# A change to a kernel

A Trainium2 kernel in raw Bass. Each change is traced through the code before it is run; then its result is given, and at the end why.

## The inputs

From the reference program:

~~~python
kernel_name = 'mk_gnn_preln_d1_gnn_r8_691f4c'
_drawn_inputs = setup_inputs
def setup_inputs(seed: int=0):
    np.random.seed(seed)
    _w = jnp.asarray
    def _rec_inputs():
        import jax
        import jax.numpy as jnp
        _gk = jax.random.key(seed)
        x = -0.0002117 + 1 * jax.random.normal(jax.random.fold_in(_gk, 1), (6250, 512), jnp.float32)
        src = jax.random.randint(jax.random.fold_in(_gk, 2), (100000,), 0, 6250, jnp.int32)
        dst = jax.random.randint(jax.random.fold_in(_gk, 3), (100000,), 0, 6250, jnp.int32)
        _o = jnp.argsort(dst, stable=True)
        src = src[_o]
        dst = dst[_o]
        return (x, src, dst)
    x, src, dst = _rec_inputs()
    def _L0_gnn_setup():
        import jax, jax.numpy as jnp
        import numpy as np
        N = 6250
        E = 50000
        D = 512
        L = 3
        INNER = (L + 1) * D
        EPS = 1e-05
        def _gcn_conv(x, W, b, src, dst):
            h = x @ W
            deg = jnp.zeros((N,), x.dtype).at[dst].add(1.0) + 1.0
            dinv = jax.lax.rsqrt(deg)
            norm = dinv[src] * dinv[dst]
            agg = jnp.zeros_like(h).at[dst].add(h[src] * norm[:, None])
            agg = agg + h * (dinv * dinv)[:, None]
            return agg + b
        key = jax.random.key(seed)
        ks = jax.random.split(key, 6)
        x = jax.random.normal(ks[0], (N, D), dtype=jnp.float32)
        edge_index = jax.random.randint(ks[1], (2, E), 0, N, dtype=jnp.int64)
        Ws = jax.random.normal(ks[2], (L, D, D), dtype=jnp.float32) / np.float32(np.sqrt(D))
        bs = jnp.zeros((L, D), jnp.float32)
        bn_gamma = jnp.ones((INNER,), jnp.float32)
        bn_beta = jnp.zeros((INNER,), jnp.float32)
        out_W = jax.random.normal(ks[3], (INNER, D), dtype=jnp.float32) / np.float32(np.sqrt(INNER))
        out_b = jnp.zeros((D,), jnp.float32)
        return {'x': x, 'edge_index': edge_index, 'Ws': Ws, 'bs': bs, 'bn_gamma': bn_gamma, 'bn_beta': bn_beta, 'out_W': out_W, 'out_b': out_b}
    _L0_gnn_all = _L0_gnn_setup()
    _L0_gnn_in = {k: v for k, v in _L0_gnn_all.items() if k in ('Ws', 'bs', 'bn_gamma', 'bn_beta', 'out_W', 'out_b')}
    del _L0_gnn_all
    return {'x': x, 'src': src, 'dst': dst, 'L0_gnn_Ws': _L0_gnn_in['Ws'], 'L0_gnn_bs': _L0_gnn_in['bs'], 'L0_gnn_bn_gamma': _L0_gnn_in['bn_gamma'], 'L0_gnn_bn_beta': _L0_gnn_in['bn_beta'], 'L0_gnn_out_W': _L0_gnn_in['out_W'], 'L0_gnn_out_b': _L0_gnn_in['out_b']}
def setup_inputs(seed=0):
    import zlib
    import numpy as np
    out = dict(_drawn_inputs(seed))
    spreads = {'L0_gnn_bs': (0.0, 0.1),
     'L0_gnn_bn_gamma': (1.0, 0.2),
     'L0_gnn_bn_beta': (0.0, 0.1),
     'L0_gnn_out_b': (0.0, 0.1)}
    factors = {}
    for name, (base, spread) in spreads.items():
        noise = np.random.default_rng([zlib.crc32(name.encode()), seed]).standard_normal(out[name].shape)
        drawn = base * np.exp(spread * noise) if base else spread * noise
        out[name] = jnp.asarray(drawn.astype(out[name].dtype))
    for name, factor in factors.items():
        out[name] = (out[name] * factor).astype(out[name].dtype)
    return out
~~~

## The kernel

This version passes the check below. Parts that the changes do not touch are left out, as marked.

~~~python
from contextlib import ExitStack
import concourse.bass as bass
from concourse import mybir
ALU = mybir.AluOpType
ACT = mybir.ActivationFunctionType
AX_X = mybir.AxisListType.X
F32 = mybir.dt.float32
F16 = mybir.dt.float16
BF16 = mybir.dt.bfloat16
I32 = mybir.dt.int32
def gnn_kernel(
    nc: bass.Bass,
# ... lines 13 to 22 left out
):
    P = 128
    N, D = x.shape
    (E,) = src.shape
    L = Ws.shape[0]
# ... lines 28 to 38 stand in the diff
    EC = E // EP
# ... lines 40 to 48 stand in the diff
        return nc.dram_tensor(name, shape, dt, kind="Internal").ap()
# ... lines 50 to 57 stand in the diff
    out_v = out.rearrange("(b p) n -> b p n", p=BN)
    with ExitStack() as ctx:
        def sb(name, shape, dt=F32, stack=ctx):
            return stack.enter_context(nc.sbuf_tensor(name, shape, dt))
        def pb(name, shape):
            return ctx.enter_context(nc.psum_tensor(name, shape, F32))
# ... lines 64 to 71 stand in the diff
        y_out = sb("y_out", [P, 2 * D])
        const_bc = sb("const_bc", [P, D])
        bnst = sb("bnst", [P, KC, NB * 6])
        dinv = sb("dinv", [P, NB])
        ident = sb("ident", [P, P])
        iota_l = sb("iota_l", [P, P])
        zeros = sb("zeros", [P, D], BF16)
        ones = sb("ones", [P, P])
        mv = sb("mv", [P, KC, 2])
        gb = sb("gb", [P, 2, PARTS * KC])
# ... lines 82 to 96 stand in the diff
            dst_f = gsb("dst_f", [EP, EC + 1])
            blk = gsb("blk", [EP, EC])
            tmp_e = gsb("tmp_e", [EP, EC])
            blk_h = gsb("blk_h", [EP, EC], BF16)
# ... lines 101 to 113 stand in the diff
            stage_src = gsb("stage_src", [EP, 1], I32)
            upper = gsb("upper", [EP, EP])
            with ExitStack() as counting:
                iota_lane = sb("iota_lane", [EP, BN, HCH], BF16, counting)
# ... lines 118 to 130 stand in the diff
        bias_bc = sb("bias_bc", [P, D])
        hT_in = sb("hT_in", [P, 2 * KC * BN])
        y_in = sb("y_in", [P, 2 * D])
        agg = pb("agg", [P, 2 * D])
        ps_u = pb("ps_u", [P, D])
        ps_z = pb("ps_z", [P, D])
        ps_t = pb("ps_t", [P, D])
        ps_y = pb("ps_y", [P, 2 * D])
# ... lines 139 to 148 left out
        rows_b_ready = sem("rows_b_ready")
        sort_scanned = sem("sort_scanned")
        sort_offset = sem("sort_offset")
        sort_chain = sem("sort_chain")
        sort_done = sem("sort_done")
# ... lines 154 to 175 stand in the diff
        uT_ready = sem("uT_ready")
        z_done = sem("z_done")
        z_ready = sem("z_ready")
        h_ready = sem("h_ready")
# ... lines 180 to 210 left out
        def pipeline(eng, iteration, lag, head=0):
            head = max(head, lag)
            for i in range(head):
                iteration(i)
            with eng.Fori(head, NB) as i:
# ... lines 216 to 223 stand in the diff
                         ).then_inc(edges_loaded, 16)
            sp.dma_start(dst_i[EP - 1:EP, 0:EC], bass.AP(dst.tensor, (EP - 1) * EC, [[EC, 1], [1, EC]])
                         ).then_inc(edges_loaded, 16)
            sp.dma_start(dst_i[EP - 1:EP, EC:EC + 1], bass.AP(dst.tensor, E - 1, [[1, 1], [1, 1]])
                         ).then_inc(edges_loaded, 16)
            sp.dma_start(src_i[:, :], src.rearrange("(p c) -> p c", p=EP)).then_inc(edges_loaded, 16)
            for n in range(NB // 7):
                sp.dma_start(hcur[:, n * 7 * D:(n + 1) * 7 * D].rearrange("p (b n) -> p b n", b=7),
                             bass.AP(x.tensor, n * 7 * BN * D, [[D, P], [BN * D, 7], [1, D]])
                             ).then_inc(x_loaded[n], 16)
            sp.dma_start(hcur[0:BN, (NB - 1) * D:NB * D], x_v[NB - 1]).then_inc(x_loaded[NB // 7], 16)
            for s_in, s_out in ((dst, edge_dst), (src, edge_src)):
                sp.dma_start(s_out[0:E, :].rearrange("(p c) o -> p (c o)", p=EP),
# ... lines 237 to 248 stand in the diff
            links = [0]
            def link(ins):
                links[0] += 1
                ins.then_inc(pool_chain, 1)
                pool.wait_ge(pool_chain, links[0])
            G = nc.gpsimd
            iota = dict(base=0, allow_small_or_imprecise_dtypes=True)
            link(G.memset(fill_i[:, 0, :], int(NO_NODE)))
# ... lines 257 to 262 stand in the diff
            link(G.memset(ones[:, :], 1.0))
            link(G.memset(ident[:, :], 0.0))
            G.affine_select(out=ident[:, :], in_=ident[:, :], compare_op=ALU.not_equal, fill=1.0,
                            base=0, pattern=[[-1, P]], channel_multiplier=1).then_inc(consts, 1)
# ... lines 267 to 273 stand in the diff
            pool.wait_ge(flag_ready, 1)
            pool.wait_ge(edges_copied, 4 * 16)
            with pool.If(pool.value_load(unsorted[0:1, 0:1], min_val=0, max_val=1) > 0):
                pool.wait_ge(sort_done, 1)
                with pool.Fori(0, EC) as c:
                    for n, (stage, col) in enumerate(((stage_pos, blk[:, bass.ds(c, 1)].bitcast(I32)),
                                                      (stage_dst, dst_i[:, bass.ds(c, 1)]),
                                                      (stage_src, src_i[:, bass.ds(c, 1)]))):
                        G.tensor_copy(stage[:, :], col).then_inc(staged, 1)
                        pool.wait_ge(staged, c * 3 + n + 1)
                    pool.sem_inc(slot_free, 1)
                    for s_out, staged_val in ((edge_dst, stage_dst), (edge_src, stage_src)):
                        nc.gpsimd.indirect_dma_start(
# ... lines 287 to 318 stand in the diff
            def link(ins):
                links[0] += 1
                ins.then_inc(chain, 1)
                dve.wait_ge(chain, links[0])
            V = nc.vector
            def refine(r, v, t):
                link(V.tensor_tensor(t, r, r, ALU.mult))
                link(V.tensor_tensor(t, t, v, ALU.mult))
                link(V.tensor_scalar(t, t, -0.5, 1.5, ALU.mult, ALU.add))
                link(V.tensor_tensor(r, r, t, ALU.mult))
# ... lines 329 to 332 left out
            link(V.tensor_scalar(tmp_e[:, :], dst_f[:, 0:EC], 1.0 / BN, -0.496, ALU.mult, ALU.add))
            link(V.tensor_scalar(blk[:, :], tmp_e[:, :], ROUND, ROUND, ALU.add, ALU.subtract))
            link(V.scalar_tensor_tensor(lane_h[:, :], blk[:, :], -float(BN), dst_f[:, 0:EC], ALU.mult, ALU.add))
            link(V.tensor_copy(blk_h[:, :], blk[:, :]))
            link(V.tensor_tensor(tmp_e[:, :], dst_f[:, 1:EC + 1], dst_f[:, 0:EC], ALU.is_lt))
            link(V.tensor_reduce(hist[:, NB:NB + 1], tmp_e[:, :], AX_X, ALU.add))
            with dve.Fori(0, NCH // 2) as pair:
                for n in range(2):
                    dve.wait_ge(eq_used, pair * 2 + n + 1)
                    at = (pair * 2 + n) * HCH
                    V.tensor_tensor(eq_blk[:, n, :, :],
                                    blk_h[:, bass.ds(at, HCH)].unsqueeze(1).to_broadcast([EP, NB, HCH]),
                                    iota_blk[:, :, :], ALU.is_equal)
                    V.tensor_tensor(eq_lane[:, n, :, :],
                                    lane_h[:, bass.ds(at, HCH)].unsqueeze(1).to_broadcast([EP, BN, HCH]),
                                    iota_lane[:, :, :], ALU.is_equal).then_inc(eq_ready, 1)
            dve.wait_ge(hist_done, 1)
# ... lines 350 to 356 stand in the diff
            link(V.tensor_tensor_scan(p_incl, ones[:, 0:NB], cnt[:, 0:NB], 0.0, ALU.mult, ALU.add))
            link(V.tensor_tensor(p_excl, p_incl, cnt[:, 0:NB], ALU.subtract))
            dve.wait_ge(flag_ready, 1)
            pos, scan = (wo_s[0:EP, :, :].rearrange("p c n -> p (c n)")[:, n * EC:(n + 1) * EC] for n in range(2))
            with dve.If(dve.value_load(unsorted[0:1, 0:1], min_val=0, max_val=1) > 0):
                V.memset(pos, 0.0).then_inc(sort_chain, 1)
                with dve.Fori(0, NB) as b:
                    dve.wait_ge(sort_chain, b * 5 + 1)
                    V.tensor_scalar(tmp_e[:, :], blk_h[:, :], iota_l[0:EP, bass.ds(b, 1)], None, ALU.is_equal
                                    ).then_inc(sort_chain, 1)
                    dve.wait_ge(sort_chain, b * 5 + 2)
                    V.tensor_tensor_scan(scan, tmp_e[:, :], tmp_e[:, :], 0.0, ALU.bypass, ALU.add
                                         ).then_inc(sort_scanned, 1)
                    dve.wait_ge(sort_offset, b + 1)
                    V.tensor_scalar(sort_off[:, 0:1], ps_z[0:EP, 0:1], p_excl[0:EP, bass.ds(b, 1)], -1.0,
                                    ALU.add, ALU.add).then_inc(sort_chain, 1)
                    dve.wait_ge(sort_chain, b * 5 + 3)
                    V.tensor_scalar(scan, scan, sort_off[:, 0:1], None, ALU.add).then_inc(sort_chain, 1)
                    dve.wait_ge(sort_chain, b * 5 + 4)
                    V.tensor_tensor(scan, scan, tmp_e[:, :], ALU.mult).then_inc(sort_chain, 1)
                    dve.wait_ge(sort_chain, b * 5 + 5)
# ... lines 378 to 407 stand in the diff
            link(V.reciprocal(dinv[0:BN, :], root))
            refine(dinv[0:BN, :], deg, newton)
            for n in range(NB // 7 + 1):
                dve.wait_ge(x_loaded[n], 16)
                for j in range(n * 7, min((n + 1) * 7, NB)):
                    last = V.bn_stats(ln_st[0:BN, j, :], hcur[0:BN, j * D:(j + 1) * D])
            link(last)
            for j in range(NB):
                last = V.bn_aggr(ln_mv[0:BN, j, :], ln_st[0:BN, j, :])
            link(last)
            mean, var = (ln_mv[0:BN, :, n] for n in range(2))
            v_eps, root, rstd, nbias, newton = (ln_r[0:BN, n, :] for n in range(5))
            V.tensor_scalar(v_eps, var, LN_EPS, None, ALU.add).then_inc(deg_ready, 1)
            dve.wait_ge(root_ready, 2)
# ... lines 422 to 439 stand in the diff
                wait(dve, rows_stored, (g - 1) * 16)
                wait(dve, hi_ready, g)
                hp = hcur[0:BN, bass.ds(j * D, D)]
                if l == 0:
                    V.tensor_scalar(hp, h_sb[0:BN, :], dinv[0:BN, bass.ds(j, 1)], 0.0, ALU.mult, ALU.max,
                                    accum_out=rowmax[0:BN, :]).then_inc(scale_steps, 2)
                else:
                    V.tensor_reduce(rowmax[0:BN, :], h_sb[0:BN, :], AX_X, ALU.max, apply_absolute_value=True
                                    ).then_inc(scale_steps, 1)
                    V.tensor_scalar(hp, h_sb[0:BN, :], dinv[0:BN, bass.ds(j, 1)], None, ALU.mult)
                    dve.wait_ge(scale_steps, g * 5 + 1)
                    V.tensor_scalar(rowmax[0:BN, :], rowmax[0:BN, :], dinv[0:BN, bass.ds(j, 1)], None, ALU.mult
                                    ).then_inc(scale_steps, 1)
                dve.wait_ge(scale_steps, g * 5 + 2)
                V.tensor_scalar(expo[0:BN, 0:1], rowmax[0:BN, :].bitcast(I32), 23, None,
                                ALU.logical_shift_right).then_inc(scale_steps, 1)
                dve.wait_ge(scale_steps, g * 5 + 3)
                V.tensor_scalar(expo[0:BN, 1:2], expo[0:BN, 0:1], 15.0, 14.0, ALU.max, ALU.subtract
                                ).then_inc(scale_steps, 1)
                dve.wait_ge(scale_steps, g * 5 + 4)
                V.tensor_scalar(expo[0:BN, 2:3], expo[0:BN, 1:2], -1.0, 254.0, ALU.mult, ALU.add
                                ).then_inc(scale_steps, 1)
                dve.wait_ge(scale_steps, g * 5 + 5)
                V.tensor_scalar(rowbuf[0:BN, :].bitcast(I32)[:, bass.ds((j & 1) * (ROW // 2) + SCALE_AT, 2)],
                                expo[0:BN, 1:3], 23, None, ALU.logical_shift_left).then_inc(hp_ready, 1)
            def low_part(l, j):
                g = l * NB + j
                dve.wait_ge(hi_ready, g + 1)
                half = (j & 1) * ROW
                c = rowbuf[0:BN, :].bitcast(F32)[:, bass.ds((j & 1) * (ROW // 2) + SCALE_AT + 1, 1)]
                V.scalar_tensor_tensor(rowbuf[0:BN, bass.ds(half + D, D)], hcur[0:BN, bass.ds(j * D, D)], c,
                                       rowbuf[0:BN, bass.ds(half, D)], ALU.mult, ALU.subtract
                                       ).then_inc(lo_ready, 1)
            def statistics(l, j):
                g = l * NB + j
                dve.wait_ge(hT_ready, g + 1)
                for c in range(KC):
                    last = V.bn_stats(bnst[:, c, bass.ds(j * 6, 6)], ps_t[:, c * BN:(c + 1) * BN])
                last.then_inc(stats_done, 1)
# ... lines 479 to 485 left out
            def scale_weights(k):
                v_eps, root, rstd, s, t, newton = (sc4[:, n, :] for n in range(6))
                dve.wait_ge(stats_done, (k + 1) * NB)
                for c in range(KC):
                    last = V.bn_aggr(mv[:, c, :], bnst[:, c, :])
                link(last)
                V.tensor_scalar(v_eps, mv[:, :, 1], BN_EPS, None, ALU.add).then_inc(bn_var, 1)
# ... lines 493 to 496 left out
                cols = slice(k * KC, (k + 1) * KC)
                link(V.tensor_tensor(s, rstd, gb[:, 0, cols], ALU.mult))
                link(V.tensor_tensor(t, mv[:, :, 0], s, ALU.mult))
                V.tensor_tensor(t, gb[:, 1, cols], t, ALU.subtract).then_inc(bn_shift, 1)
                dve.wait_ge(wo_loaded, (k + 1) * 16)
                if k:
                    dve.wait_ge(y_done, k * NB)
                for c in range(KC):
                    last = V.tensor_scalar(wo_s[:, c, :], wo[:, c, :], s[:, c:c + 1], None, ALU.mult)
                last.then_inc(ws_ready, 1)
# ... lines 507 to 521 stand in the diff
                        step_matrices(l, i)
                    if live(i - 1):
                        q = l * NB + i - 1
                        dve.wait_ge(agg_done, q + 1)
                        wait(dve, u_turned, q)
                        V.tensor_tensor(u_sb[0:BN, :], agg[0:BN, bass.ds(((i - 1) & 1) * D, D)],
                                        hcur[0:BN, bass.ds((i - 1) * D, D)], ALU.add).then_inc(u_ready, 1)
                    if live(i - 3) and l < L - 1:
                        scale_rows(l + 1, i - 3)
                    if live(i - 2):
# ... lines 532 to 539 left out
                        V.scalar_tensor_tensor(h_sb[0:BN, :], ps_z[0:BN, :], dinv[0:BN, bass.ds(j, 1)],
                                               bias_bc[0:BN, :], ALU.mult, ALU.add).then_inc(z_ready, 1)
                    if live(i - 3):
                        statistics(l + 1, i - 3)
                    if live(i - 1):
# ... lines 545 to 548 left out
                        half = ((i - 1) & 1) * D
                        V.tensor_tensor(y_out[0:BN, bass.ds(half, D)], ps_y[0:BN, bass.ds(half, D)], y_in[0:BN, bass.ds(half, D)],
                                        ALU.add).then_inc(y_ready, 1)
                    if live(i - 3) and l < L - 1:
                        low_part(l + 1, i - 3)
                return run
            for l in range(L):
                scale_weights(l)
                pipeline(dve, layer_round(l), 3)
            scale_weights(L)
            def last_pass(j):
                q = L * NB + j
                half = (j & 1) * D
                dve.wait_ge(y_done, q + 1)
                dve.wait_ge(y_loaded, q * 16 + 16)
                V.tensor_tensor(y_in[0:BN, bass.ds(half, D)], y_in[0:BN, bass.ds(half, D)], const_bc[0:BN, :],
                                ALU.add).then_inc(out_part, 1)
                dve.wait_ge(out_part, j + 1)
                dve.wait_ge(y_stored, q * 16 - 16)
                V.tensor_tensor(y_out[0:BN, bass.ds(half, D)], ps_y[0:BN, bass.ds(half, D)], y_in[0:BN, bass.ds(half, D)],
                                ALU.add).then_inc(y_ready, 1)
            pipeline(dve, last_pass, 0)
        @block.tensor
# ... lines 572 to 578 stand in the diff
                for n in range(2):
                    pe.wait_ge(eq_ready, pair * 2 + n + 1)
                    for t in range(HCH):
                        last = T.matmul(ps_c[0:BN, 0:NB], eq_lane[:, n, :, t], eq_blk[:, n, :, t],
                                        start=False, stop=False)
                    last.then_inc(eq_used, 1)
            T.matmul(ps_c[0:EP, 0:NB], zeros[:, 0:EP], zeros[:, 0:NB], start=False, stop=True
                     ).then_inc(hist_done, 1)
            pe.wait_ge(hist_copied, 1)
            T.matmul(ps_c[:, 64:64 + NB + 1], ones[0:EP, :], hist[:, :], start=True, stop=True
                     ).then_inc(cnt_done, 1)
            pe.wait_ge(flag_ready, 1)
            with pe.If(pe.value_load(unsorted[0:1, 0:1], min_val=0, max_val=1) > 0):
                scan_end = wo_s[0:EP, :, :].rearrange("p c n -> p (c n)")[:, 2 * EC - 1:2 * EC]
                with pe.Fori(0, NB) as b:
# ... lines 594 to 604 stand in the diff
                wait(pe, stats_done, g)
                wait(pe, hT_ready, g)
                for c in range(KC):
                    last = T.transpose(ps_t[:, c * BN:(c + 1) * BN], h_sb[0:BN, c * P:(c + 1) * P],
                                       ident[0:BN, 0:BN])
                last.then_inc(h_turned, 1)
            pipeline(pe, lambda i: turn_h(0, i), 0, 1)
            def const_row(k):
                pe.wait_ge(bn_shift, k + 1)
                pe.wait_ge(wo_loaded, (k + 1) * 16)
                for c in range(KC):
                    last = T.matmul(ps_c[0:BN, :], sc4[:, 4, c:c + 1].to_broadcast([P, BN]), wo[:, c, :],
                                    start=(c == 0), stop=(c == KC - 1))
                last.then_inc(const_done, 1)
                pe.wait_ge(ws_ready, k + 1)
            def layer_round(l):
                def run(i):
                    if live(i):
                        q = l * NB + i
                        bank = agg[:, bass.ds((i & 1) * D, D)]
# ... lines 625 to 640 stand in the diff
                        q = l * NB + i - 1
                        pe.wait_ge(u_ready, q + 1)
                        wait(pe, uT_ready, q)
                        for c in range(KC):
                            last = T.transpose(ps_u[:, c * BN:(c + 1) * BN], u_sb[0:BN, c * P:(c + 1) * P],
                                               ident[0:BN, 0:BN])
                        last.then_inc(u_turned, 1)
                    if live(i):
                        q = l * NB + i
                        half = i & 1
                        pe.wait_ge(hT_loaded, q * 16 + 16)
                        wait(pe, y_ready, q - 1)
                        for c in range(KC):
                            last = T.matmul(ps_y[0:BN, bass.ds(half * D, D)],
                                            hT_in[:, c * BN:(c + 1) * BN], wo_s[:, c, :],
                                            start=(c == 0), stop=(c == KC - 1))
                        last.then_inc(y_done, 1)
                    if live(i - 1):
# ... lines 659 to 663 left out
                        for c in range(KC):
                            last = T.matmul(ps_z[0:BN, :], uT_sb[:, c * BN:(c + 1) * BN], wl[:, c, :],
                                            start=(c == 0), stop=(c == KC - 1))
                        last.then_inc(z_done, 1)
# ... lines 668 to 670 left out
            for l in range(L):
                const_row(l)
                pipeline(pe, layer_round(l), 3)
            const_row(L)
            with pe.Fori(0, NB // 2) as m:
                for n in range(2):
                    pe.wait_ge(h3_ready, m * 2 + n + 1)
                    pe.wait_ge(y_ready, m * 2 + (L * NB + n - 1))
                    for c in range(KC):
                        at = (n * KC + c) * BN
                        last = T.matmul(ps_y[0:BN, n * D:(n + 1) * D], hT_in[:, at:at + BN], wo_s[:, c, :],
                                        start=(c == 0), stop=(c == KC - 1))
                    last.then_inc(y_done, 1)
        @block.scalar
        def _(act):
# ... lines 686 to 696 left out
            def high_part(l, j):
                g = l * NB + j
                half = (j & 1) * ROW
                act.wait_ge(hp_ready, g + 1)
                c = rowbuf[0:BN, :].bitcast(F32)[:, bass.ds((j & 1) * (ROW // 2) + SCALE_AT + 1, 1)]
                A.activation(rowbuf[0:BN, bass.ds(half, D)], hcur[0:BN, bass.ds(j * D, D)], ACT.Copy, scale=c
                             ).then_inc(hi_ready, 1)
            def store_rows(l, j):
# ... lines 705 to 707 left out
                act.dma_start(row_table[l % 2][bass.ds(j * P, P), :], rowbuf[:, bass.ds((j & 1) * ROW, ROW)]
                              ).then_inc(rows_stored, 16)
            def keep_hT(l, j):
                g = l * NB + j
                act.wait_ge(h_turned, g + 1)
                if l == L:
                    A.activation(hcur[:, bass.ds(j * D, KC * BN)], ps_t[:, 0:KC * BN], ACT.Copy
                                 ).then_inc(hT_ready, 1)
                    return
                half = (j & 1) * (KC * BN)
                wait(act, hT_stored, g * 16 - 16)
                A.activation(hT_out[:, bass.ds(half, KC * BN)], ps_t[:, 0:KC * BN], ACT.Copy
# ... lines 720 to 722 left out
                act.dma_start(hT_dram[l % 2][bass.ds(j, 1), :, :].rearrange("o p n -> (o p) n"),
                              hT_out[:, bass.ds(half, KC * BN)]).then_inc(hT_stored, 16)
# ... lines 725 to 737 left out
            def load_y(l, j):
# ... lines 739 to 741 left out
                at = bass.ds((j & 1) * D, D)
                if l == 0:
                    act.dma_start(y_in[0:BN, at], x_v[bass.ds(j, 1), :, :].rearrange("o p n -> (o p) n")
                                  ).then_inc(y_loaded, 16)
                else:
                    act.dma_start(y_in[:, at], y_dram[bass.ds(j, 1), :, :].rearrange("o p n -> (o p) n")
                                  ).then_inc(y_loaded, 16)
            def layer_start(l):
                if l < L:
# ... lines 751 to 759 left out
                if l < L:
# ... lines 761 to 763 left out
            def layer_round(l):
                def run(i):
                    if live(i):
                        q = l * NB + i
                        wait(act, y_done, q)
                        act.dma_start(hT_in[:, 0:KC * BN],
# ... lines 770 to 772 left out
                    if live(i - 3) and l < L - 1:
# ... lines 774 to 780 left out
                    if live(i - 1):
# ... lines 782 to 784 left out
                        A.activation(uT_sb[:, :], ps_u[:, 0:KC * BN], ACT.Copy).then_inc(uT_ready, 1)
                    if live(i - 3) and l < L - 1:
# ... lines 787 to 794 left out
            act.wait_ge(tables_ready, 1)
            for l in range(L):
                layer_start(l)
                pipeline(act, layer_round(l), 3)
            layer_start(L)
            def last_pass(i):
                if live(i):
                    load_y(L, i)
                    act.wait_ge(y_done, L * NB + i - 1)
                    A.activation(hT_in[:, bass.ds((i & 1) * (KC * BN), KC * BN)],
                                 hcur[:, bass.ds(i * D, KC * BN)], ACT.Copy).then_inc(h3_ready, 1)
                if live(i - 1):
                    q = L * NB + i - 1
# ... lines 808 to 811 left out
            act.wait_ge(hT_ready, (L + 1) * NB)
            pipeline(act, last_pass, 1)
            act.wait_ge(y_stored, (L + 1) * NB * 16)
# ... lines 815 to 817 left out
def kernel(**inputs):
# ... lines 819 to 828 left out
    for i, (shape, dtype) in enumerate(_OUTS):
# ... lines 830 to 835 left out
~~~

## The check

Each version is built for the chip and then run in the instruction-level simulator with its race detector on. The run must end, and the outputs must be finite and agree with the reference within bounds. A version can fail by a data race, a semaphore race, a deadlock, NaN or inf, wrong values, a read of memory that it has not written, or a refusal by the build. The simulator fills memory that was never written with NaN and refuses most reads of bytes that still belong to an earlier tile.

## Change 1, to the kernel above

~~~diff
--- before.py
+++ after.py
@@ -28,11 +28,14 @@
     KC = D // P
     BN = 125
     NB = N // BN
-    NT = -(-E // P)
     RING = 16
-    SRING = 8
-    STEPS = -(-(NT + NB - 1) // (2 * RING)) * 2 * RING
-    SC = -(-STEPS // P)
+    NT = -(-E // (P * RING)) * RING
+    UT = 2
+    NU = NT // UT
+    RU = RING // UT
+    SRING = 4
+    ROUNDS = NT // RING
+    TC = -(-NT // P)
     ROW = 2 * D + 16
     SCALE_AT = D
     EP = 125
@@ -40,9 +43,12 @@
     HCH = 16
     NCH = EC // HCH
     assert N == NB * BN and E == EP * EC and EC % (2 * HCH) == 0 and D == KC * P
-    assert KC * BN <= 512 and NB % 2 == 0 and STEPS <= SC * P
+    assert KC * BN <= 512 and NB % 2 == 0 and ROUNDS % 2 == 1 and TC * P <= 2 * D
     LN_EPS = BN_EPS = 1e-5
     ROUND = 12582912.0
+    FILL = TC * P * P - E
+    FP = 96
+    assert FILL % FP == 0
     NO_NODE = 100000.0 * 4
     PARTS = L + 1
     def dram(name, shape, dt):
@@ -50,8 +56,8 @@
     row_table = [dram(f"row_table{n}", (NB * P, ROW), F16) for n in range(2)]
     hT_dram = [dram(f"hT_dram{n}", (NB, P, KC * BN), F32) for n in range(2)]
     y_dram = dram("y_dram", (NB, P, D), F32)
-    edge_dst = dram("edge_dst", (NT * P, 1), I32)
-    edge_src = dram("edge_src", (NT * P, 1), I32)
+    edge_dst = dram("edge_dst", (TC * P * P, 1), I32)
+    edge_src = dram("edge_src", (TC * P * P, 1), I32)
     out_w_v = out_W.rearrange("(k c p) n -> k p c n", p=P, c=KC)
     w_v = Ws.rearrange("l (c p) n -> l p c n", p=P)
     x_v = x.rearrange("(b p) n -> b p n", p=BN)
@@ -64,8 +70,10 @@
         def sem(name):
             return ctx.enter_context(nc.semaphore(name))
         hcur = sb("hcur", [P, NB * D])
-        idx = sb("idx", [P, SC * P], I32)
-        dloc = sb("dloc", [P, SC * P])
+        idx = sb("idx", [P, TC * P], I32)
+        dst_t = sb("dst_t", [P, TC * P])
+        nodes = sb("nodes", [P, 2 * P])
+        first_node = sb("first_node", [P, NB])
         h_sb = sb("h_sb", [P, D])
         rowbuf = sb("rowbuf", [P, 2 * ROW], F16)
         hT_out = sb("hT_out", [P, 2 * KC * BN])
@@ -82,15 +90,16 @@
         sc4 = sb("sc4", [P, 6, KC])
         rowmax = sb("rowmax", [P, 1])
         expo = sb("expo", [P, 3], I32)
-        ends = sb("ends", [1, NB + 1], I32)
+        plan = sb("plan", [1, 3 * NB], I32)
+        need = sb("need", [1, NU], I32)
         idx_stage = sb("idx_stage", [P, 2 * RING], I32)
-        ln_mv = sb("ln_mv", [P, NB, 2])
         ln_r = sb("ln_r", [P, 5, NB])
         wo = sb("wo", [P, KC, D])
         wo_s = sb("wo_s", [P, KC, D])
         with ExitStack() as graph:
             def gsb(name, shape, dt=F32):
                 return sb(name, shape, dt, graph)
+            ln_mv = gsb("ln_mv", [P, NB, 2])
             ln_st = gsb("ln_st", [P, NB, 6])
             dst_i = gsb("dst_i", [EP, EC + 1], I32)
             src_i = gsb("src_i", [EP, EC], I32)
@@ -101,13 +110,13 @@
             lane_h = gsb("lane_h", [EP, EC], BF16)
             hist = gsb("hist", [EP, NB + 1])
             cnt = gsb("cnt", [P, NB + 1])
-            rows_b = gsb("rows_b", [P, 8, NB])
-            cmp3 = gsb("cmp3", [P, SC, NB])
-            p_of = gsb("p_of", [P, SC])
-            step_b = gsb("step_b", [P, 4, SC])
-            tile_of = gsb("tile_of", [P, SC], I32)
+            rows_b = gsb("rows_b", [P, 6, NB])
+            diag = gsb("diag", [NB, NB])
+            blk_cols = gsb("blk_cols", [NB, 2])
+            iota_u = gsb("iota_u", [NB, NU])
+            used = gsb("used", [NB, NU])
             unsorted = gsb("unsorted", [1, 1], I32)
-            fill_i = gsb("fill_i", [1, 2, NT * P - E], I32)
+            fill_i = gsb("fill_i", [FP, 2, FILL // FP], I32)
             sort_off = gsb("sort_off", [EP, 2])
             stage_pos = gsb("stage_pos", [EP, 1], I32)
             stage_dst = gsb("stage_dst", [EP, 1], I32)
@@ -118,13 +127,13 @@
                 iota_blk = sb("iota_blk", [EP, NB, HCH], BF16, counting)
                 eq_lane = sb("eq_lane", [EP, 2, BN, HCH], BF16, counting)
                 eq_blk = sb("eq_blk", [EP, 2, NB, HCH], BF16, counting)
-            tile_dst = gsb("tile_dst", [P, SC, P], I32)
-            tile_src = gsb("tile_src", [P, SC, P], I32)
-            step_dst = gsb("step_dst", [P, SC, P])
-            step_src = gsb("step_src", [P, SC, P])
-            step_q = gsb("step_q", [P, SC, P])
+            tile_dst = gsb("tile_dst", [P, TC, P], I32)
+            tile_src = gsb("tile_src", [P, TC, P], I32)
+            turn_dst = gsb("turn_dst", [P, TC, P])
+            turn_src = gsb("turn_src", [P, TC, P])
+            turn_q = gsb("turn_q", [P, TC, P])
         ring = sb("ring", [P, RING * ROW], F16)
-        smat = sb("smat", [P, SRING * P], BF16)
+        smat = sb("smat", [P, SRING * UT * P], BF16)
         u_sb = sb("u_sb", [P, D])
         uT_sb = sb("uT_sb", [P, KC * BN])
         wl = sb("wl", [P, KC, D])
@@ -154,22 +163,24 @@
         pool_chain = sem("pool_chain")
         staged = sem("staged")
         scattered = sem("scattered")
-        tiles_known = sem("tiles_known")
-        tiles_fetched = [sem(f"tiles_fetched{n}") for n in range(2)]
-        steps_made = sem("steps_made")
-        steps_turned = sem("steps_turned")
+        tiles_loaded = sem("tiles_loaded")
+        turns_ready = sem("turns_ready")
+        turned = sem("turned")
+        used_ready = sem("used_ready")
+        need_done = sem("need_done")
         tables_ready = sem("tables_ready")
         deg_ready = sem("deg_ready")
         root_ready = sem("root_ready")
         chain = sem("chain")
         x_loaded = [sem(f"x_loaded{n}") for n in range(NB // 7 + 1)]
         ln_ready = sem("ln_ready")
+        nodes_ready = sem("nodes_ready")
         idx_ready = sem("idx_ready")
         gathered = [sem(f"gathered{n}") for n in range(RING)]
         slot_free = sem("slot_free")
         landed = sem("landed")
-        s_ready = sem("s_ready")
-        steps_done = sem("steps_done")
+        s_ready = [sem(f"s_ready{n}") for n in range(L)]
+        steps_done = [sem(f"steps_done{n}") for n in range(L)]
         agg_done = sem("agg_done")
         u_ready = sem("u_ready")
         u_turned = sem("u_turned")
@@ -216,8 +227,6 @@
                 iteration(i)
             for i in range(NB, NB + lag):
                 iteration(i)
-        def blk_cols(t, j, width=D, used=D):
-            return t[:, bass.ds(j * width, used)]
         @block.sync
         def _(sp):
             sp.dma_start(dst_i[0:EP - 1, :], bass.AP(dst.tensor, 0, [[EC, EP - 1], [1, EC + 1]])
@@ -237,12 +246,12 @@
                              s_in.rearrange("(p c) -> p c", p=EP)).then_inc(edges_copied, 16)
             sp.wait_ge(consts, 1)
             for n, s_out in enumerate((edge_dst, edge_src)):
-                sp.dma_start(s_out[E:NT * P, :].rearrange("(a c) o -> a (c o)", a=1), fill_i[:, n, :]
+                sp.dma_start(s_out[E:TC * P * P, :].rearrange("(a c) o -> a (c o)", a=FP), fill_i[:, n, :]
                              ).then_inc(edges_copied, 16)
             for l in range(L):
-                with sp.Fori(0, STEPS // RING) as r:
+                with sp.Fori(0, ROUNDS) as r:
                     for n in range(RING):
-                        sp.wait_ge(gathered[n], r * 16 + 16 * (l * (STEPS // RING) + 1))
+                        sp.wait_ge(gathered[n], r * 16 + 16 * (l * ROUNDS + 1))
                         sp.sem_inc(landed, 1)
         @block.gpsimd
         def _(pool):
@@ -257,6 +266,7 @@
             G.memset(fill_i[:, 1, :], 0).then_inc(consts, 1)
             pool.wait_ge(consts, 1)
             link(G.iota(iota_l[:, :], [[1, P]], channel_multiplier=0, **iota))
+            link(G.iota(first_node[:, :], [[BN, NB]], channel_multiplier=0, **iota))
             link(G.iota(iota_lane[:, :, :], [[1, BN], [0, HCH]], channel_multiplier=0, **iota))
             link(G.iota(iota_blk[:, :, :], [[1, NB], [0, HCH]], channel_multiplier=0, **iota))
             link(G.memset(zeros[:, :], 0.0))
@@ -267,7 +277,7 @@
             pool.wait_ge(consts, 2)
             link(G.affine_select(out=upper[:, :], in_=ones[0:EP, 0:EP], compare_op=ALU.is_gt, fill=0.0,
                                  base=0, pattern=[[1, EP]], channel_multiplier=-1))
-            link(G.iota(p_of[:, :], [[P, SC]], channel_multiplier=1, **iota))
+            link(G.iota(iota_u[:, :], [[1, NU]], channel_multiplier=0, **iota))
             link(G.memset(rowbuf[:, :], 0.0))
             G.memset(y_out[:, :], 0.0).then_inc(consts, 1)
             pool.wait_ge(consts, 3)
@@ -287,32 +297,33 @@
                             out=s_out, out_offset=bass.IndirectOffsetOnAxis(ap=stage_pos[:, :], axis=0),
                             in_=staged_val[:, :], in_offset=None).then_inc(scattered, 16)
                     pool.wait_ge(scattered, c * 32 + 32)
-            pool.wait_ge(tiles_known, 1)
-            for n, (table, fetched) in enumerate(((edge_dst, tile_dst), (edge_src, tile_src))):
-                for c in range(SC):
-                    nc.gpsimd.indirect_dma_start(
-                        out=fetched[:, c, :], out_offset=None, in_=table.rearrange("(t p) o -> t (p o)", p=P),
-                        in_offset=bass.IndirectOffsetOnAxis(ap=tile_of[:, c:c + 1], axis=0)
-                    ).then_inc(tiles_fetched[n], 16)
+            for table, tile in ((edge_dst, tile_dst), (edge_src, tile_src)):
+                pool.dma_start(tile[:, :, :], table.rearrange("(c t p) o -> t c (p o)", t=P, c=TC)
+                               ).then_inc(tiles_loaded, 16)
+            def gather_round(l, r, m, steps_wait):
+                G.tensor_copy(idx_stage[:, m * RING:(m + 1) * RING], idx[:, bass.ds(r * RING, RING)]
+                              ).then_inc(idx_ready, 1)
+                pool.wait_ge(idx_ready, r + (l * ROUNDS + 1))
+                for n in range(RING):
+                    if steps_wait and n % UT == 0:
+                        steps = pool.value_load(need[0:1, bass.ds(r * RU + (n // UT - RU), 1)],
+                                                min_val=1, max_val=NU + NB + SRING)
+                        pool.wait_ge(steps_done[l], steps)
+                        pool.sem_inc(slot_free, 1)
+                    G.indirect_dma_start(
+                        out=ring[:, n * ROW:(n + 1) * ROW], out_offset=None, in_=row_table[l % 2],
+                        in_offset=bass.IndirectOffsetOnAxis(
+                            ap=idx_stage[:, m * RING + n:m * RING + n + 1], axis=0)
+                    ).then_inc(gathered[n], 16)
             pool.wait_ge(tables_ready, 1)
             for l in range(L):
                 pool.wait_ge(rows_stored, 16 * NB * (l + 1))
-                with pool.Fori(0, STEPS // (2 * RING)) as two:
-                    for m in range(2):
-                        first = two * (2 * RING) + (l * STEPS + m * RING)
-                        pool.wait_ge(steps_done, first + 1)
-                        pool.sem_inc(slot_free, 1)
-                        G.tensor_copy(idx_stage[:, m * RING:(m + 1) * RING],
-                                      idx[:, bass.ds(two * (2 * RING) + m * RING, RING)]).then_inc(idx_ready, 1)
-                        pool.wait_ge(idx_ready, two * 2 + (l * (STEPS // RING) + m + 1))
-                        for n in range(RING):
-                            pool.wait_ge(steps_done, first + n + 1)
-                            pool.sem_inc(slot_free, 1)
-                            G.indirect_dma_start(
-                                out=ring[:, n * ROW:(n + 1) * ROW], out_offset=None, in_=row_table[l % 2],
-                                in_offset=bass.IndirectOffsetOnAxis(
-                                    ap=idx_stage[:, m * RING + n:m * RING + n + 1], axis=0)
-                            ).then_inc(gathered[n], 16)
+                if l:
+                    pool.wait_ge(landed, l * NT)
+                gather_round(l, 0, 0, False)
+                with pool.Fori(0, ROUNDS // 2) as two:
+                    for m in (1, 2):
+                        gather_round(l, two * 2 + m, m % 2, True)
         @block.vector
         def _(dve):
             links = [0]
@@ -350,7 +361,7 @@
             link(V.tensor_copy(hist[:, 0:NB], ps_c[0:EP, 0:NB]))
             V.tensor_scalar(dinv[0:BN, :], hist[:, 0:NB], 1.0, None, ALU.add).then_inc(deg_ready, 1)
             V.tensor_copy(cnt[0:1, 0:1], hist[0:1, 0:1]).then_inc(hist_copied, 1)
-            p_incl, p_excl, t_first, t_end, n_steps, e_incl, shift, spare = (rows_b[:, n, :] for n in range(8))
+            p_incl, p_excl, u_first, u_end, n_steps, shift = (rows_b[:, n, :] for n in range(6))
             dve.wait_ge(cnt_done, 1)
             link(V.tensor_copy(cnt[:, :], ps_c[:, 64:64 + NB + 1]))
             V.tensor_scalar(unsorted[0:1, 0:1], cnt[0:1, NB:NB + 1], 1.0, None, ALU.min).then_inc(flag_ready, 1)
@@ -378,30 +389,24 @@
                     V.tensor_tensor(pos, pos, scan, ALU.add).then_inc(sort_chain, 1)
                 dve.wait_ge(sort_chain, NB * 5 + 1)
                 V.tensor_copy(blk[:, :].bitcast(I32), pos).then_inc(sort_done, 1)
-            link(V.tensor_scalar(t_first, p_excl, 1.0 / P, -0.498, ALU.mult, ALU.add))
-            link(V.tensor_scalar(t_first, t_first, ROUND, ROUND, ALU.add, ALU.subtract))
-            link(V.tensor_scalar(t_end, p_incl, 1.0 / P, 0.498, ALU.mult, ALU.add))
-            link(V.tensor_scalar(t_end, t_end, ROUND, ROUND, ALU.add, ALU.subtract))
-            link(V.tensor_tensor(n_steps, t_end, t_first, ALU.subtract))
+            half = 0.5 - 0.5 / (UT * P)
+            link(V.tensor_scalar(u_first, p_excl, 1.0 / (UT * P), -half, ALU.mult, ALU.add))
+            link(V.tensor_scalar(u_first, u_first, ROUND, ROUND, ALU.add, ALU.subtract))
+            link(V.tensor_scalar(u_end, p_incl, 1.0 / (UT * P), half, ALU.mult, ALU.add))
+            link(V.tensor_scalar(u_end, u_end, ROUND, ROUND, ALU.add, ALU.subtract))
+            link(V.tensor_tensor(n_steps, u_end, u_first, ALU.subtract))
             link(V.tensor_scalar(n_steps, n_steps, 1.0, None, ALU.max))
-            link(V.tensor_tensor_scan(e_incl, ones[:, 0:NB], n_steps, 0.0, ALU.mult, ALU.add))
-            link(V.tensor_tensor(shift, e_incl, n_steps, ALU.subtract))
-            link(V.tensor_tensor(shift, shift, t_first, ALU.subtract))
-            link(V.memset(ends[:, :], 0))
-            link(V.tensor_copy(ends[0:1, 1:NB], e_incl[0:1, 0:NB - 1]))
-            link(V.memset(ends[:, NB:NB + 1], STEPS))
-            b_of, sh_of, t_of, b_first = (step_b[:, n, :] for n in range(4))
-            link(V.tensor_tensor(cmp3[:, :, :], e_incl.unsqueeze(1).to_broadcast([P, SC, NB]),
-                                 p_of[:, :].unsqueeze(2).to_broadcast([P, SC, NB]), ALU.is_le))
-            link(V.tensor_reduce(b_of, cmp3[:, :, :], AX_X, ALU.add))
-            link(V.tensor_tensor(cmp3[:, :, :], iota_l[:, 0:NB].unsqueeze(1).to_broadcast([P, SC, NB]),
-                                 b_of.unsqueeze(2).to_broadcast([P, SC, NB]), ALU.is_equal))
-            link(V.tensor_tensor(cmp3[:, :, :], cmp3[:, :, :], shift.unsqueeze(1).to_broadcast([P, SC, NB]),
-                                 ALU.mult))
-            link(V.tensor_reduce(sh_of, cmp3[:, :, :], AX_X, ALU.add))
-            link(V.tensor_tensor(t_of, p_of[:, :], sh_of, ALU.subtract))
-            link(V.tensor_scalar(b_first, b_of, float(BN), None, ALU.mult))
-            V.tensor_scalar(tile_of[:, :], t_of, float(NT - 1), None, ALU.min).then_inc(tiles_known, 1)
+            link(V.tensor_tensor(u_end, u_first, n_steps, ALU.add))
+            link(V.tensor_tensor_scan(shift, ones[:, 0:NB], n_steps, 0.0, ALU.mult, ALU.add))
+            link(V.tensor_tensor(shift, shift, u_end, ALU.subtract))
+            for n, row in enumerate((u_first, u_end, shift)):
+                link(V.tensor_copy(plan[0:1, n * NB:(n + 1) * NB], row[0:1, :]))
+            for n, row in enumerate((u_first, n_steps)):
+                link(V.tensor_tensor(diag[:, :], row[0:NB, :], ident[0:NB, 0:NB], ALU.mult))
+                link(V.tensor_reduce(blk_cols[:, n:n + 1], diag[:, :], AX_X, ALU.add))
+            link(V.tensor_scalar(used[:, :], iota_u[:, :], blk_cols[:, 0:1], -1.0, ALU.subtract, ALU.subtract))
+            V.tensor_scalar(used[:, :], used[:, :], 0.0, blk_cols[:, 1:2], ALU.max, ALU.min
+                            ).then_inc(used_ready, 1)
             dve.wait_ge(root_ready, 1)
             deg, root, newton = (ln_r[0:BN, n, :] for n in range(3))
             link(V.tensor_copy(deg, dinv[0:BN, :]))
@@ -422,18 +427,18 @@
             link(V.reciprocal(rstd, root))
             refine(rstd, v_eps, newton)
             V.scalar_tensor_tensor(nbias, mean, -1.0, rstd, ALU.mult, ALU.mult).then_inc(ln_ready, 1)
-            dve.wait_ge(tiles_fetched[0], SC * 16)
-            for c in range(SC):
-                V.tensor_scalar(step_dst[:, c, :], tile_dst[:, c, :], b_first[:, c:c + 1], None, ALU.subtract)
-            dve.wait_ge(tiles_fetched[1], SC * 16)
-            link(V.tensor_copy(step_src[:, :, :], tile_src[:, :, :]))
-            link(V.tensor_scalar(step_q[:, :, :], step_src[:, :, :], 1.0 / BN, -0.496, ALU.mult, ALU.add))
-            link(V.tensor_scalar(step_q[:, :, :], step_q[:, :, :], ROUND, ROUND, ALU.add, ALU.subtract))
-            V.scalar_tensor_tensor(step_src[:, :, :], step_q[:, :, :], float(P - BN), step_src[:, :, :],
-                                   ALU.mult, ALU.add).then_inc(steps_made, 1)
-            dve.wait_ge(steps_turned, 1)
-            V.tensor_copy(dloc[:, :], agg[:, 0:SC * P])
-            V.tensor_copy(idx[:, :], ps_y[:, 0:SC * P]).then_inc(tables_ready, 1)
+            dve.wait_ge(tiles_loaded, 2 * 16)
+            V.tensor_copy(turn_dst[:, :, :], tile_dst[:, :, :])
+            link(V.tensor_copy(turn_src[:, :, :], tile_src[:, :, :]))
+            link(V.tensor_scalar(turn_q[:, :, :], turn_src[:, :, :], 1.0 / BN, -0.496, ALU.mult, ALU.add))
+            link(V.tensor_scalar(turn_q[:, :, :], turn_q[:, :, :], ROUND, ROUND, ALU.add, ALU.subtract))
+            V.scalar_tensor_tensor(turn_src[:, :, :], turn_q[:, :, :], float(P - BN), turn_src[:, :, :],
+                                   ALU.mult, ALU.add).then_inc(turns_ready, 1)
+            dve.wait_ge(turned, 1)
+            V.tensor_copy(dst_t[:, :], agg[:, 0:TC * P])
+            V.tensor_copy(idx[:, :], ps_y[:, 0:TC * P])
+            dve.wait_ge(need_done, 1)
+            V.tensor_scalar(need[:, :], ps_z[0:1, 0:NU], float(SRING), None, ALU.add).then_inc(tables_ready, 1)
             def scale_rows(l, j):
                 g = l * NB + j
                 dve.wait_ge(h_ready, g + 1)
@@ -507,15 +512,24 @@
                 dve.wait_ge(const_done, k + 1)
                 link(V.tensor_tensor(const_bc[0:BN, :], const_bc[0:BN, :], ps_c[0:BN, :], ALU.add))
             def step_matrices(l, j):
-                lo = dve.value_load(ends[0:1, bass.ds(j, 1)], min_val=0, max_val=STEPS - 1)
-                hi = dve.value_load(ends[0:1, bass.ds(j + 1, 1)], min_val=1, max_val=STEPS)
-                with dve.Fori(lo, hi) as p:
-                    dve.wait_ge(landed, p + (l * STEPS + 1))
-                    dve.wait_ge(steps_done, p + (l * STEPS + 1 + RING - SRING))
-                    V.tensor_scalar(smat[:, bass.ds((p & (SRING - 1)) * P, P)], iota_l[:, :],
-                                    dloc[:, bass.ds(p, 1)],
-                                    ring[:, :].bitcast(F32)[:, bass.ds((p & (RING - 1)) * (ROW // 2) + SCALE_AT, 1)],
-                                    ALU.is_equal, ALU.mult).then_inc(s_ready, 1)
+                block_nodes = nodes[:, bass.ds((j & 1) * P, P)]
+                V.tensor_scalar(block_nodes, iota_l[:, :], first_node[:, bass.ds(j, 1)], None, ALU.add
+                                ).then_inc(nodes_ready, 1)
+                dve.wait_ge(nodes_ready, j + (l * NB + 1))
+                first = dve.value_load(plan[0:1, bass.ds(j, 1)], min_val=0, max_val=NU - 1)
+                end = dve.value_load(plan[0:1, bass.ds(j + NB, 1)], min_val=1, max_val=NU)
+                shift = dve.value_load(plan[0:1, bass.ds(j + 2 * NB, 1)], min_val=0, max_val=NB)
+                with dve.Fori(first, end) as u:
+                    p = u + shift
+                    dve.wait_ge(landed, u * UT + (l * NT + UT))
+                    dve.wait_ge(steps_done[l], p + 1)
+                    for t in range(UT):
+                        at = (u & (RU - 1)) * (UT * ROW // 2) + (t * ROW // 2 + SCALE_AT)
+                        last = V.tensor_scalar(smat[:, bass.ds((p & (SRING - 1)) * (UT * P) + t * P, P)],
+                                               block_nodes, dst_t[:, bass.ds(u * UT + t, 1)],
+                                               ring[:, :].bitcast(F32)[:, bass.ds(at, 1)],
+                                               ALU.is_equal, ALU.mult)
+                    last.then_inc(s_ready[l], 1)
             def layer_round(l):
                 def run(i):
                     if live(i):
@@ -572,7 +586,8 @@
         def _(pe):
             T = nc.tensor
             pe.sem_inc(eq_used, 2)
-            pe.sem_inc(steps_done, RING)
+            for l in range(L):
+                pe.sem_inc(steps_done[l], SRING)
             pe.wait_ge(consts, 3)
             T.matmul(ps_c[0:EP, 0:NB], zeros[:, 0:EP], zeros[:, 0:NB], start=True, stop=False)
             with pe.Fori(0, NCH // 2) as pair:
@@ -594,11 +609,13 @@
                     pe.wait_ge(sort_scanned, b + 1)
                     T.matmul(ps_z[0:EP, 0:1], upper[:, :], scan_end, start=True, stop=True
                              ).then_inc(sort_offset, 1)
-            pe.wait_ge(steps_made, 1)
-            for out_ps, step in ((agg, step_dst), (ps_y, step_src)):
-                for c in range(SC):
-                    last = T.transpose(out_ps[:, c * P:(c + 1) * P], step[:, c, :], ident[:, :])
-            last.then_inc(steps_turned, 1)
+            pe.wait_ge(used_ready, 1)
+            T.matmul(ps_z[0:1, 0:NU], ones[0:NB, 0:1], used[:, :], start=True, stop=True).then_inc(need_done, 1)
+            pe.wait_ge(turns_ready, 1)
+            for out_ps, turn in ((agg, turn_dst), (ps_y, turn_src)):
+                for c in range(TC):
+                    last = T.transpose(out_ps[:, c * P:(c + 1) * P], turn[:, c, :], ident[:, :])
+            last.then_inc(turned, 1)
             def turn_h(l, j):
                 g = l * NB + j
                 pe.wait_ge(h_ready, g + 1)
@@ -625,16 +642,19 @@
                         wait(pe, u_ready, q - 1)
                         if l == 0 and isinstance(i, int) and i == 0:
                             pe.wait_ge(tables_ready, 1)
-                        lo = pe.value_load(ends[0:1, bass.ds(i, 1)], min_val=0, max_val=STEPS - 1)
-                        hi = pe.value_load(ends[0:1, bass.ds(i + 1, 1)], min_val=1, max_val=STEPS)
+                        first = pe.value_load(plan[0:1, bass.ds(i, 1)], min_val=0, max_val=NU - 1)
+                        end = pe.value_load(plan[0:1, bass.ds(i + NB, 1)], min_val=1, max_val=NU)
+                        shift = pe.value_load(plan[0:1, bass.ds(i + 2 * NB, 1)], min_val=0, max_val=NB)
                         T.matmul(bank, zeros[:, 0:P], zeros[:, :], start=True, stop=False)
-                        with pe.Fori(lo, hi) as p:
-                            s = smat[:, bass.ds((p & (SRING - 1)) * P, P)]
-                            pe.wait_ge(s_ready, p + (l * STEPS + 1))
-                            T.matmul(bank, s, ring[:, bass.ds((p & (RING - 1)) * ROW, D)],
-                                     start=False, stop=False)
-                            T.matmul(bank, s, ring[:, bass.ds((p & (RING - 1)) * ROW + D, D)],
-                                     start=False, stop=False).then_inc(steps_done, 1)
+                        with pe.Fori(first, end) as u:
+                            p = u + shift
+                            pe.wait_ge(s_ready[l], p + 1)
+                            for t in range(UT):
+                                s = smat[:, bass.ds((p & (SRING - 1)) * (UT * P) + t * P, P)]
+                                for part in range(2):
+                                    at = (u & (RU - 1)) * (UT * ROW) + (t * ROW + part * D)
+                                    last = T.matmul(bank, s, ring[:, bass.ds(at, D)], start=False, stop=False)
+                            last.then_inc(steps_done[l], 1)
                         T.matmul(bank, zeros[:, 0:P], zeros[:, :], start=False, stop=True
                                  ).then_inc(agg_done, 1)
                     if live(i - 1):
~~~

### Trace

1. Hunks, in order.
- Constants: E=100000, NB=50, NT=49*16=784, UT=2, NU=392, RU=8, SRING=4, ROUNDS=49, TC=7, FILL=114688-100000=14688=96*153.
- `edge_dst`/`edge_src` grow to 114688 rows.
- SBUF: `dst_t` replaces `dloc`; `nodes`, `first_node`, `plan` and `need` are new; `ln_mv` moves into the graph stack; `diag`, `blk_cols`, `iota_u`, `used` and `turn_*` replace the step tables.
- Semaphores: five new setup ones, `nodes_ready`, and per-layer `s_ready[l]`, `steps_done[l]`.
- SP: fill on 96 partitions; `landed` loop of 49 rounds.
- Pool: plain tile loads; `gather_round` with a loaded threshold.
- DVE: unit planning, `need`, and a new `step_matrices`.
- PE: `need` matmul in `ps_z`, transposes into `agg`/`ps_y`, unit loop.

2. Asserts: 800%32=0, 49 odd, 896<=1024, 14688%96=0. All hold.

3. Space. Persistent bytes per partition: hcur 102400, idx and dst_t 7168, nodes 1024, first_node 200, h_sb 2048, rowbuf 4160, hT_out 4000, y_out 4096, const_bc 2048, bnst 4800, dinv 200, ident+iota_l+ones 1536, zeros 1024, mv+gb+sc4+rowmax+expo 272, plan 600, need 1568, idx_stage 128, ln_r 1000, wo+wo_s 16384: 154656. The late set is ring 33280, smat 2048, u_sb 2048, uT_sb 2000, wl 8192, bias_bc 2048, hT_in 4000, y_in 4096: 57712. Total 212368 against about 212,800, so about 400 remain. Padding to 32 bytes adds 144; padding to 64 adds about 500. The first fits, narrowly. The graph set is 27508 plus 17920, below 57712.

4. Does the tile load overwrite live counting buffers? `tile_dst` shares bytes with `iota_lane` and `eq_lane`, and the `tiles_known` wait is gone. Pool still has `pool.wait_ge(flag_ready, 1)`. DVE raises it after `hist_done` and `cnt_done`, so the PE reads and DVE accesses of those buffers are over. `edges_copied, 4 * 16` orders the DRAM side, and inside the If every scatter is waited. This closes.

5. Is `ln_mv` read after the graph bytes are reused? The printed reads are `v_eps` and `nbias`, both before `ln_ready`, and late buffers are used after `tables_ready`. ACT's normalisation lines are left out; `rstd` and `nbias` sit in persistent `ln_r`.

6. New constants: `first_node` and `iota_u` are linked on Pool before `consts` reaches 3. PE waits for 3 before its histogram and DVE waits for `hist_done`. Both are written before the first DVE read.

7. Unit plan. half=0.498046875. For p_excl=256k+255, the rounded argument is k+0.498, giving k. For p_incl=256k+1 it is k+0.502, giving k+1; for 256k it gives k. The fractions are exact in fp32. `shift` = inclusive sum minus u_end, so p=u+shift runs from the exclusive sum. Block 0 has shift 0; the last has at most 49. `first`<=390 and `end`<=391 lie within the declared ranges.

8. `need`. `diag` moves row values to partitions 0..49. Each `used` entry is clamp(u-u_first+1, 0, n_steps), and the ones matmul sums 50 partitions into 392 columns, inside one bank. Result: the number of steps on units up to u, plus 4. For u=0 it is at least 5; the total stays under 446. `ps_z` is free: the sort branch precedes `used_ready` on DVE, and the later z matmuls follow `tables_ready`.

9. Is `idx` safe when the increment now sits on the `need` instruction? The Trainium skill (VectorE) says a same-engine read-after-write is not protected by the drain, but these are reads by Pool. Its TensorE and PSUM pages give ScalarE/VectorE queues as strict FIFO, and the signal is on a later DVE instruction. DVE's own reads of `dst_t` come after `landed`, which descends from `tables_ready` through Pool and SP. That chain orders them.

10. Data shape. Tile index c*128+t sits on partition t, and the transposes put edge p on partition p, column c*128+t. `dst_t[:, u*2+t]` is therefore tile 2u+t, and `idx` columns agree. Fill destinations are 400000, matching no node. `nodes` lanes 125..127 match the next block, but only `agg[0:BN]` is read.

11. Ring, hand run. Unit u uses slots 2(u&7) and +1, F16 offset (u&7)*2080+t*1040, F32 scale offset (u&7)*1040+t*520+512. Round 1, n=0 loads `need[0]`; n=14 loads `need[7]`; round 48, n=14 loads `need[383]`. Each is the unit that held the slot. A unit shared by two blocks counts both steps. `landed` threshold for u=0 is 2, for u=391 would be 784; both fit the SP counts.

12. Is the index stage overwritten while a gather still reads it? The copy for round r now precedes any wait of that round. Slot r%2 last served round r-2, and round r-1 waited for `need` through unit 8(r-2)+7, which requires those tiles landed. Rounds 0 and 1 of a later layer are covered by `pool.wait_ge(landed, l * NT)`. The same wait covers unit 391, which no block consumes, and keeps one DMA per `gathered[n]` in flight.

13. Across layers, does unguarded round 0 overwrite rows still being read? `rows_stored` at 16*NB*(l+1) implies every block's aggregation of the prior layer ended, hence every ring read. `smat`: step p needs `steps_done[l]`>=p+1 with 4 preloaded, so step p-4 is done. At a layer start, DVE has already waited for the last `agg_done`.

14. `nodes` halves alternate: before block j overwrites its half, DVE has waited for `agg_done` of block j-2, which follows the readers. The read-after-write on the scalar engine stream is covered by `nodes_ready` at j+l*50+1.

15. Deadlock? Round r needs only units of round r-1 consumed; those are gathered already and need no later gather. DVE runs at most 4 steps ahead of PE, and PE's bank wait on `u_ready` q-1 is served in DVE's previous iteration. `idx_ready` counts 49 per layer. Progress holds.

16. Weighing: the riskiest accesses are the slot reuse by loaded thresholds, closed by `need` and the `landed, l * NT` wait, and the tile load over counting bytes, closed by `flag_ready`. What remains is the narrow space margin and the register use of the added loads, which no printed line decides. A pass is the likeliest outcome.

Verdict before the run: it passes the check (chance of passing: 82 in 100).

### Result

The version passed the check.

## Why change 1 passed

A near version failed with a data race:

~~~text
RaceCondition: Single-core race (core 0)
WRITE(nodes) without proper synchronization with prior op READ(nodes) which is DVE instruction #788, but this WRITE is only synchronized with DVE instructions through #780.
[cut]
~~~

From that version to this one:

~~~diff
--- before.py
+++ after.py
@@ -73,5 +73,5 @@
         idx = sb("idx", [P, TC * P], I32)
         dst_t = sb("dst_t", [P, TC * P])
-        nodes = sb("nodes", [P, P])
+        nodes = sb("nodes", [P, 2 * P])
         first_node = sb("first_node", [P, NB])
         h_sb = sb("h_sb", [P, D])
@@ -94,5 +94,4 @@
         need = sb("need", [1, NU], I32)
         idx_stage = sb("idx_stage", [P, 2 * RING], I32)
-        ln_mv = sb("ln_mv", [P, NB, 2])
         ln_r = sb("ln_r", [P, 5, NB])
         wo = sb("wo", [P, KC, D])
@@ -101,4 +100,5 @@
             def gsb(name, shape, dt=F32):
                 return sb(name, shape, dt, graph)
+            ln_mv = gsb("ln_mv", [P, NB, 2])
             ln_st = gsb("ln_st", [P, NB, 6])
             dst_i = gsb("dst_i", [EP, EC + 1], I32)
@@ -513,5 +513,6 @@
                 link(V.tensor_tensor(const_bc[0:BN, :], const_bc[0:BN, :], ps_c[0:BN, :], ALU.add))
             def step_matrices(l, j):
-                V.tensor_scalar(nodes[:, :], iota_l[:, :], first_node[:, bass.ds(j, 1)], None, ALU.add
+                block_nodes = nodes[:, bass.ds((j & 1) * P, P)]
+                V.tensor_scalar(block_nodes, iota_l[:, :], first_node[:, bass.ds(j, 1)], None, ALU.add
                                 ).then_inc(nodes_ready, 1)
                 dve.wait_ge(nodes_ready, j + (l * NB + 1))
@@ -526,5 +527,5 @@
                         at = (u & (RU - 1)) * (UT * ROW // 2) + (t * ROW // 2 + SCALE_AT)
                         last = V.tensor_scalar(smat[:, bass.ds((p & (SRING - 1)) * (UT * P) + t * P, P)],
-                                               nodes[:, :], dst_t[:, bass.ds(u * UT + t, 1)],
+                                               block_nodes, dst_t[:, bass.ds(u * UT + t, 1)],
                                                ring[:, :].bitcast(F32)[:, bass.ds(at, 1)],
                                                ALU.is_equal, ALU.mult)
~~~

The easiest place to break is the rewrite of `nodes` at the start of each `step_matrices`. The steps of block j-1 read that buffer, and when block 1 of layer 0 begins DVE has waited on nothing that follows the last of block 0's reads.

The line that keeps it right is `block_nodes = nodes[:, bass.ds((j & 1) * P, P)]`. Block j now writes the half last read by block j-2. One iteration earlier DVE passed `dve.wait_ge(agg_done, q + 1)` with q = l * NB + j-2. PE reaches that increment only after its `s_ready[l]` waits, which follow those reads. At a layer start, block 0 takes half 0, last read by block 48, and even block 49's `agg_done` has been waited for.

The near version wrote all of `nodes[:, :]` each time. Its message, `WRITE(nodes)` against `READ(nodes)` by DVE #788 with ordering only through #780, fits this: #788 is probably the last `smat` instruction of block j-1, and the gap of eight matches its last SRING = 4 steps of UT = 2 instructions, which no `steps_done[l]` wait covers yet. The rule comes from the message: a write by one DVE compute instruction needs a wait or an explicit drain that covers the earlier read of the same bytes by another, even though both are on DVE. Slot reuse in the ring and `idx_stage` holds through `need`, the `rows_stored` wait and `pool.wait_ge(landed, l * NT)`.

On a chip. No chip run of this version is shown, and a pass in the simulator leaves that open.

The trace in hindsight. The forecast was right. Step 14 decided it, naming the alternating halves and the `agg_done` of block j-2, although step 16 ranked ring slots and the tile load as riskier. Step 14 has one false phrase: "on the scalar engine stream". Both the write of `block_nodes` and its readers are `V.tensor_scalar`, so the stream is DVE; the `nodes_ready` wait quoted there is right. Step 4 also pairs `tile_dst` with `eq_lane`: with buffers laid out in the order of the code, its 3584 bytes end inside the 4000 of `iota_lane`, and it is `tile_src` that reaches `eq_lane`; the `flag_ready` argument covers both. The recount confirms the 212368 bytes with about 400 left, the graph's 27508, the `need` ceiling below 446 (440 steps plus 4) and the ring offsets. The result settles the space and register doubts for build and simulator. Step 5 left ACT's normalisation lines open because they are not printed.

To carry over. When a per-block scratch tile is rewritten by the engine that also reads it, check that a wait before each rewrite covers the last reads of those same bytes. If the nearest such wait trails by one block, count whether two alternating halves reach back far enough.
